# Conditioned attention, expert and MLP layers chained over two sequence slots

A Trainium2 kernel in raw Bass, and a series of changes to it. Each change is traced through the code, then its result is given.

The kernel takes four sequences through a routed-expert layer, five attentions and two MLPs, two sequences (slots) per trip of a two-trip loop. `schedule()` merges both slots' steps into one list, with slot 1 displaced by `SLOT_LAG`, and every engine walks that list through `follow`, running only the step kinds it has handlers for. Besides the two `OUT` tensors, PSUM tiles come from two rings, `BIG` and `SMALL`, of two tiles each; a use waits until the use two places earlier is freed, and full and free semaphores count the uses. In the last attention, `top` makes score tiles, Pool's `chosen` subtracts `e_rest` from `e_all` into `ptop`, and `topT` transposes `ptop` back into a big tile. Units g of that stage are numbered over both slots, and `p_done` counts finished `chosen` calls.

## The inputs

The reference program's inputs, by name, type and shape:

~~~text
x: float32 [4, 256, 128]
cond_1024: float32 [4, 128]
ctx_1024: float32 [4, 256, 128]
L0_xcond_ln_gamma: float32 [128]
L0_xcond_ln_beta: float32 [128]
L0_xcond_Wq: float32 [128, 128]
L0_xcond_Wk: float32 [128, 128]
L0_xcond_Wv: float32 [128, 128]
L0_xcond_router_W: float32 [384, 3]
L0_xcond_router_b: float32 [3]
L0_xcond_e_w1: float32 [3, 384, 256]
L0_xcond_e_b1: float32 [3, 256]
L0_xcond_e_w2: float32 [3, 256, 128]
L0_xcond_e_b2: float32 [3, 128]
L0_xcond_gate_w1: float32 [384, 128]
L0_xcond_gate_b1: float32 [128]
L0_xcond_gate_w2: float32 [128, 128]
L0_xcond_gate_b2: float32 [128]
L0_xcond_out_w: float32 [128, 128]
L0_xcond_out_b: float32 [128]
L1_xcond_Wq: float32 [128, 128]
L1_xcond_bq: float32 [128]
L1_xcond_Wkv: float32 [128, 256]
L1_xcond_bkv: float32 [256]
L1_xcond_Wp: float32 [128, 128]
L1_xcond_bp: float32 [128]
L1_xcond_Wss_q: float32 [128, 256]
L1_xcond_bss_q: float32 [256]
L1_xcond_Wss_kv: float32 [128, 256]
L1_xcond_bss_kv: float32 [256]
L2_xcond_ada_w: float32 [128, 768]
L2_xcond_ada_b: float32 [768]
L2_xcond_qkv_w: float32 [128, 384]
L2_xcond_qkv_b: float32 [384]
L2_xcond_self_o_w: float32 [128, 128]
L2_xcond_self_o_b: float32 [128]
L2_xcond_norm2_g: float32 [128]
L2_xcond_norm2_b: float32 [128]
L2_xcond_q_w: float32 [128, 128]
L2_xcond_q_b: float32 [128]
L2_xcond_kv_w: float32 [128, 256]
L2_xcond_kv_b: float32 [256]
L2_xcond_cross_o_w: float32 [128, 128]
L2_xcond_cross_o_b: float32 [128]
L2_xcond_mlp_w1: float32 [128, 512]
L2_xcond_mlp_b1: float32 [512]
L2_xcond_mlp_w2: float32 [512, 128]
L2_xcond_mlp_b2: float32 [128]
L3_xcond_w_ada: float32 [128, 1152]
L3_xcond_b_ada: float32 [1152]
L3_xcond_w_qkv: float32 [128, 384]
L3_xcond_b_qkv: float32 [384]
L3_xcond_w_so: float32 [128, 128]
L3_xcond_b_so: float32 [128]
L3_xcond_w_q: float32 [128, 128]
L3_xcond_b_q: float32 [128]
L3_xcond_w_kv: float32 [128, 256]
L3_xcond_b_kv: float32 [256]
L3_xcond_w_co: float32 [128, 128]
L3_xcond_b_co: float32 [128]
L3_xcond_w_m1: float32 [128, 1024]
L3_xcond_b_m1: float32 [1024]
L3_xcond_w_m2: float32 [512, 128]
L3_xcond_b_m2: float32 [128]
~~~

## The kernel

This version passes the check below. Parts that the changes do not touch are left out, as marked.

~~~python
from contextlib import ExitStack
import concourse.bass as bass
from concourse import mybir
F32 = mybir.dt.float32
BF16 = mybir.dt.bfloat16
ALU = mybir.AluOpType
ACT = mybir.ActivationFunctionType
AX_X = mybir.AxisListType.X
B, T, C = 4, 256, 128
NT = T // 128
SLOTS = 2
H, D = 16, 8
HP = H // 2
E3, HID0 = 3, 256
HID = 512
WIN, SHIFT = 64, 32
PARTS = 3
BLOCKS = 6
ROWS = BLOCKS * D
ROWSM = ROWS + 2
TURN_LAG = 1
VW = 32
PT_UNITS = 4
CHOSEN_BUFS = 3
SLOT_LAG = 8.0
NEG = -3.0e37
SCALE0 = float(C) ** -0.5
SCALE = float(D) ** -0.5
MATS = {
    "early": [("l0_q", C), ("l0_k", C), ("l0_v", C)],
    "l0": [("l0_router", 3 * E3)] + [(f"l0_w1_{e}_{i}", HID0) for e in range(E3) for i in range(3)]
    + [(f"l0_w2_{e}_{i}", C) for e in range(E3) for i in range(2)]
    + [(f"l0_g1_{i}", C) for i in range(3)] + [("l0_g2", C), ("l0_out", C)],
    "mod": [("mod", 14 * C), ("gate", 5 * C)],
# ... lines 35 to 41 left out
GROUP_AT = {}
# ... lines 43 to 47 left out
MAT_COLS = _n
COLS = ["ln_g", "ln_b"] + [f"mod{i}" for i in range(14)] + [f"anchor{i}" for i in range(7)]
COLS += [f"{x}{a}" for a in range(5) for x in ("bq", "bk")]
COLS += ["n2_g", "n2_b"] + [f"l2_b1_{i}" for i in range(4)] + [f"l3_b1_{i}" for i in range(8)]
COL = {n: i for i, n in enumerate(COLS)}
ROWV = ["router", "e0", "e1", "e2", "g2", "out"] + [f"{x}{a}" for a in range(5) for x in ("bv", "bo")]
ROWV += ["l2_b2", "l3_b2"] + [f"gate{i}" for i in range(5)]
ROW = {n: i for i, n in enumerate(ROWV)}
SC = dict(q=0, kv=1, l2a=2, l2m=3, l3a=4, l3c=5, l3m=6)
SH = {k: v + 7 for k, v in SC.items()}
GATE = dict(l2a=0, l2m=1, l3a=2, l3c=3, l3m=4)
LN_L0, LN_Q, LN_KV, LN_2A, LN_2C, LN_2M, LN_3A, LN_3C, LN_3M = range(9)
EPS = [1e-5, 1e-5, 1e-5, 1e-6, 1e-6, 1e-6, 1e-6, 1e-6, 1e-6]
UPDATES_BEFORE = [0, 1, 0, 2, 3, 4, 5, 6, 7]
A_L1, A_2S, A_2C, A_3W, A_3C = range(5)
NORMS_FOR = [LN_KV, LN_2A, LN_2C, LN_3A, LN_3C]
def sequence_steps():
    def norm(*ns):
        return [(1.0, ("stats", n)) for n in ns] + [(0.8, ("apply", n)) for n in ns] + [(1.0, ("turn", n)) for n in ns]
    def attention(a):
        steps = [(3.5, ("qkv", a)), (3.0, ("stack_write", a)), (3.5, ("stack_read", a))]
        if a == A_3C:
            for j in range(HP + TURN_LAG + 1):
                if j < HP:
                    steps += [(2.5, ("top", j)), (2.5, ("rest", j))]
                if TURN_LAG <= j < HP + TURN_LAG:
                    steps.append((0.5, ("topT", j - TURN_LAG)))
                if j >= TURN_LAG + 1:
                    steps.append((0.5, ("values", a, j - TURN_LAG - 1)))
        elif a == A_3W:
            steps += [(1.8, ("windows", u)) for u in range(2)]
            steps += [(1.0, ("maxT", a)), (2.5, ("max_rows", a))]
            steps += [(1.8, ("windows_T", u)) for u in range(2)]
            steps += [(2.0, ("window_values", h)) for h in range(2)]
        else:
            steps += [(1.2, ("scores", a, j)) for j in range(HP)]
            steps += [(1.0, ("maxT", a)), (2.5, ("max_rows", a))]
            for j in range(HP + 1):
                if j < HP:
                    steps.append((0.5, ("scores_T", a, j)))
                if j >= 1:
                    steps.append((1.7, ("values", a, j - 1)))
        return steps + [(1.5, ("out_natural", a)), (1.0, ("out_turn", a)), (1.5, ("project", a))]
    steps = [(1.0, ("cond",)), (2.0, ("mods",)), (1.0, ("gates",))] + norm(LN_L0)
    steps += [(1.5, ("l0_qkv",)), (2.5, ("l0_scores",)), (1.0, ("l0_normalise",)), (1.2, ("l0_probs_turn",)), (1.2, ("l0_evidence",)),
              (2.0, ("l0_router",)), (1.0, ("l0_router_norm",)), (2.5, ("l0_hidden", 0)), (2.5, ("l0_hidden", 1)),
              (1.5, ("l0_experts",)), (1.5, ("l0_routed_turn",)), (2.5, ("l0_out",))]
    steps += norm(LN_Q, LN_KV) + attention(A_L1)
    steps += norm(LN_2A) + attention(A_2S)
    steps += norm(LN_2C) + attention(A_2C)
    steps += norm(LN_2M) + [(2.0, ("gelu",)), (2.5, ("mlp2",))]
    steps += norm(LN_3A) + attention(A_3W)
    steps += norm(LN_3C) + attention(A_3C)
    steps += norm(LN_3M) + [(2.0, ("swiglu",)), (2.5, ("swiglu_up",)), (2.5, ("mlp3",)), (1.0, ("store",))]
    return steps
def schedule():
    timed = []
    for s in range(SLOTS):
        at = s * SLOT_LAG
        for n, (takes, step) in enumerate(sequence_steps()):
            timed.append((at, s, n, step))
            at += takes
    return [(s, *step) for _, s, _, step in sorted(timed, key=lambda e: e[:3])]
def psum_plan(order):
    big, small = [], []
    for s, kind, *args in order:
        key = (s, kind, *args)
        if kind in ("gates", "l0_hidden", "l0_experts", "scores", "scores_T", "windows", "windows_T", "top", "topT", "out_natural",
                    "gelu", "swiglu", "swiglu_up"):
            big.append(key)
        elif kind in ("mods", "turn", "l0_scores", "l0_probs_turn", "l0_evidence", "l0_router", "l0_routed_turn", "maxT",
                      "out_turn", "project", "mlp2", "mlp3"):
            small.append(key)
        elif kind in ("l0_qkv", "qkv"):
            small.extend([key, (s, "v", *args)])
        elif kind == "l0_out":
            small.extend([(s, "l0_gate"), key])
    return big, small
NBIG, NSMALL = 2, 2
class Ring:
    def __init__(self, keys, size):
        self.size = size
        self.use = {k: n for n, k in enumerate(keys)}
        assert len(self.use) == len(keys)
        self.per_round = [len(range(e, len(keys), size)) for e in range(size)]
    def at(self, key):
        n = self.use[key]
        return n % self.size, n // self.size
def chain_kernel(nc: bass.Bass, ins, out):
    order = schedule()
    big_keys, small_keys = psum_plan(order)
    top_order = [(s, *a) for s, kind, *a in order if kind == "top"]
    top_unit = {key: n for n, key in enumerate(top_order)}
    big_ring, small_ring = Ring(big_keys, NBIG), Ring(small_keys, NSMALL)
    with ExitStack() as ctx:
        def sb(name, shape, dt=F32):
            return ctx.enter_context(nc.sbuf_tensor(name, shape, dt))
        def sem(name):
            return ctx.enter_context(nc.semaphore(name))
        def per_slot_sb(name, shape, dt=F32):
            return [sb(f"{name}{s}", shape, dt) for s in range(SLOTS)]
        W = sb("weights", [128, MAT_COLS])
# ... lines 150 to 179 left out
        V = per_slot_sb("V", [128, NT * H, VW])
        rowmax = per_slot_sb("rowmax", [128, NT, 2, HP])
        negmax = per_slot_sb("negmax", [16, 2, T], BF16)
        PT = per_slot_sb("PT", [128, 2 * PT_UNITS + 2, NT, T])
# ... lines 184 to 195 left out
        OT = [PT[s][:, 8:10].rearrange("p a b t -> p (a b) t") for s in range(SLOTS)]
        p0 = [PT[s][:, 8, :, :] for s in range(SLOTS)]
        p0T = [PT[s][:, 9, :, :] for s in range(SLOTS)]
        NR = len(ROWV) * C
        rowf = PT[0][0:3].rearrange("p a b t -> p (a b t)")[:, 0:NR]
        rowr = PT[1][0:3].rearrange("p a b t -> p (a b t)")[:, 0:NR]
        s1 = sb("s1", [128, 2, 4, T])
        m8 = sb("m8", [128, 2, 2, 4, 8])
        ntop = sb("ntop", [128, 2, 4])
        e_all = sb("e_all", [128, 2, 4, T])
        e_rest = sb("e_rest", [128, 2, 4, T])
        ptop = sb("ptop", [128, CHOSEN_BUFS, 4, T])
        BIG = [ctx.enter_context(nc.psum_tensor(f"big{e}", [128, 2, 512], F32)) for e in range(NBIG)]
        SMALL = [ctx.enter_context(nc.psum_tensor(f"small{e}", [128, 512], F32)) for e in range(NSMALL)]
        OUT = [ctx.enter_context(nc.psum_tensor(f"out{s}", [128, 512], F32)) for s in range(SLOTS)]
        scratch = [nc.dram_tensor(f"parts_scratch{s}", (2, BLOCKS, 128, T), BF16, kind="Internal").ap()
                   for s in range(SLOTS)]
        big_full = [sem(f"big_full{e}") for e in range(NBIG)]
        big_free = [sem(f"big_free{e}") for e in range(NBIG)]
        small_full = [sem(f"small_full{e}") for e in range(NSMALL)]
        small_free = [sem(f"small_free{e}") for e in range(NSMALL)]
# ... lines 217 to 224 left out
        PER_SEQ = dict(
# ... lines 226 to 232 left out
        S = {n: [sem(f"{n}{s}") for s in range(SLOTS)] for n in PER_SEQ}
# ... lines 234 to 236 left out
        CONSTS = 2 + SLOTS + 1
        block = ctx.enter_context(nc.Block())
        def w(name, lo=0, n=None):
            at, width = MAT_AT[name]
            return W[:, at + lo:at + (width if n is None else lo + n)]
        def col(name, n=1):
            return cols[:, COL[name]:COL[name] + n]
        def row(name):
            return rows3[:, ROW[name]:ROW[name] + 1, :].to_broadcast([3, NT, C])
        def of(name, s, it, k):
            assert 0 < k <= PER_SEQ[name], (name, k)
            return S[name][s], it * PER_SEQ[name] + k
        def big_filled(it, key):
            e, k = big_ring.at(key)
            return big_full[e], it * big_ring.per_round[e] + k + 1
        def big_is_free(it, key):
            e, k = big_ring.at(key)
            return big_free[e], it * big_ring.per_round[e] + k + 1
        def small_filled(it, key):
            e, k = small_ring.at(key)
            return small_full[e], it * small_ring.per_round[e] + k + 1
        def small_is_free(it, key):
            e, k = small_ring.at(key)
            return small_free[e], it * small_ring.per_round[e] + k + 1
        def big_taken(it, key):
            f, v = big_is_free(it, key)
            return f, v + 1
        def small_taken(it, key):
            f, v = small_is_free(it, key)
            return f, v + 1
        def tiles(it, free=(), taken=()):
            need = {}
            for keys, extra in ((free, 1), (taken, 2)):
                for key in keys:
                    ring, sems, ready = (small_ring, small_free, "s") if key in small_ring.use else (big_ring, big_free, "b")
                    e, k = ring.at(key)
                    need[ready, e] = max(need.get((ready, e), (0,))[0], k + extra), sems[e], ring.per_round[e]
            return [(f, it * n + k) for k, f, n in need.values()]
        def big(key):
            return BIG[big_ring.at(key)[0]]
        def small(key):
            return SMALL[small_ring.at(key)[0]]
        def big_freed(key):
            return big_free[big_ring.at(key)[0]]
        def small_freed(key):
            return small_free[small_ring.at(key)[0]]
        def big_ready(key):
            return big_full[big_ring.at(key)[0]]
        def small_ready(key):
            return small_full[small_ring.at(key)[0]]
        def nat(ap):
            return ap[:, 0:T].rearrange("p (t c) -> p t c", t=NT)
        def follow(it, steps):
            for s, kind, *args in order:
                if kind in steps:
                    steps[kind](s, it, *args)
# ... lines 293 to 298 left out
            def load_inputs(s, it):
                b = it * SLOTS + s
                sp.dma_start(x[s][:, :, :], ins["x"][bass.ds(b, 1)].rearrange("b (t p) c -> p (b t) c", p=128)).then_inc(S["loaded"][s], 16)
                sp.dma_start(cond[s][:, :], ins["condT"][bass.ds(b, 1)].rearrange("b p o -> p (b o)")).then_inc(S["loaded"][s], 16)
                sp.dma_start(cT[s][:, :], ins["ctxT"][bass.ds(b, 1)].rearrange("b p t -> p (b t)")).then_inc(S["loaded"][s], 16)
                sp.dma_start(cx[s][:, :, :], ins["ctx"][bass.ds(b, 1)].rearrange("b (t p) c -> p (b t) c", p=128)).then_inc(S["loaded"][s], 16)
# ... lines 305 to 329 left out
            def store(s, it):
                sp.wait_ge(*of("x_updated", s, it, 8))
                sp.sem_inc(passed["sp"], 1)
                sp.dma_start(out[bass.ds(it * SLOTS + s, 1)].rearrange("b (t p) c -> p (b t) c", p=128), x[s][:, :, :]).then_inc(S["stored"][s], 16)
# ... lines 334 to 341 left out
        def _(pe):
            def turn(key, s, src, it, taken=()):
                for t in tiles(it, free=[key], taken=taken):
                    pe.wait_ge(*t)
                for t in range(NT):
                    mm = pe.transpose(small(key)[:, t * 128:(t + 1) * 128], src(t), ident[:, :])
                mm.then_inc(small_ready(key), 1)
            def bias_rows(dst, name, ones, start=True):
                return pe.matmul(dst, ones[:, :], row(name), start=start, stop=False, skip_group_check=True)
            def natural(key, it, terms, name, ones=None, taken=()):
                for t in tiles(it, free=[key], taken=taken):
                    pe.wait_ge(*t)
                dst = small(key)
                bias_rows(nat(dst), name, ones3 if ones is None else ones)
                for t in range(NT):
                    for i, (a, m) in enumerate(terms):
                        mm = pe.matmul(dst[:, t * 128:(t + 1) * 128], a[:, t * 128:(t + 1) * 128], m, start=False,
                                       stop=(i == len(terms) - 1), skip_group_check=True)
                mm.then_inc(small_ready(key), 1)
            def mods(s, it):
                key = (s, "mods")
                pe.wait_ge(*of("silu_step", s, it, 2))
# ... lines 364 to 374 left out
                for bank, lo, n in ((0, 0, 2), (1, 2, 3)):
                    dst = big(key)[:, bank, 0:n * C]
                    pe.matmul(dst, ones3[:, :], rows3[:, ROW["gate0"] + lo:ROW["gate0"] + lo + n, :], start=True, stop=False, skip_group_check=True)
                    mm = pe.matmul(dst, siluB[s][:, :], w("gate", lo * C, n * C), start=False, stop=True, skip_group_check=True)
                mm.then_inc(big_ready(key), 1)
            def norm_turn(s, it, n):
                pe.wait_ge(*of("xn_done", s, it, n + 1))
                turn((s, "turn", n), s, lambda t: xn[s][:, n % 2, t, :], it)
            def l0_qkv(s, it):
                key = (s, "l0_qkv")
                for t in tiles(it, free=[key], taken=[(s, "turn", LN_L0)]):
                    pe.wait_ge(*t)
                pe.matmul(small(key)[:, 0:T], w("l0_q"), hT[s][:, :], start=True, stop=True)
                pe.matmul(small(key)[:, T:2 * T], w("l0_k"), cT[s][:, :], start=True, stop=True).then_inc(small_ready(key), 1)
                key = (s, "v")
                pe.wait_ge(*small_is_free(it, key))
                for t in range(NT):
                    mm = pe.matmul(small(key)[:, t * C:(t + 1) * C], cT[s][:, t * 128:(t + 1) * 128], w("l0_v"), start=True, stop=True)
                mm.then_inc(small_ready(key), 1)
            def l0_scores(s, it):
                key = (s, "l0_scores")
                for t in tiles(it, free=[key], taken=[(s, "l0_qkv")]):
# ... lines 397 to 399 left out
                mm.then_inc(small_ready(key), 1)
            def l0_probs_turn(s, it):
                key = (s, "l0_probs_turn")
                pe.wait_ge(*of("softmax0_step", s, it, 4))
# ... lines 404 to 407 left out
                mm.then_inc(small_ready(key), 1)
            def l0_evidence(s, it):
                key = (s, "l0_evidence")
                for t in tiles(it, free=[key], taken=[(s, "v"), (s, "l0_probs_turn")]):
# ... lines 412 to 447 left out
                                           start=False, stop=(c == 1), skip_group_check=True)
                mm.then_inc(big_ready(key), 1)
            def l0_routed_turn(s, it):
                pe.wait_ge(*big_taken(it, (s, "l0_experts")))
                turn((s, "l0_routed_turn"), s, lambda t: upd[s][:, t, :], it)
            def l0_out(s, it):
                natural((s, "l0_gate"), it, [(hid[s][:, 6, :], w("l0_g2"))], "g2", twos3)
                natural((s, "l0_out"), it, [(oT[s], w("l0_out"))], "out", taken=[(s, "l0_routed_turn")])
            def qkv(s, it, a):
                kv = {A_L1: kvT, A_2S: hT, A_2C: cT, A_3W: hT, A_3C: cT}[a][s]
                key = (s, "qkv", a)
                norms = [(s, "turn", NORMS_FOR[a])] + [(s, "turn", LN_Q)] * (a == A_L1)
                for t in tiles(it, free=[key], taken=norms):
                    pe.wait_ge(*t)
                pe.matmul(small(key)[:, 0:T], w(f"q{a}"), hT[s][:, :], start=True, stop=True)
                pe.matmul(small(key)[:, T:2 * T], w(f"k{a}"), kv[:, :], start=True, stop=True).then_inc(small_ready(key), 1)
                natural((s, "v", a), it, [(kv, w(f"v{a}"))], f"bv{a}")
            def scores(s, it, a, j):
                key = (s, "scores", a, j)
                if j == 0:
                    pe.wait_ge(*of("stacked", s, it, 64 * (a + 1)))
                pe.wait_ge(*big_is_free(it, key))
                for t in range(NT):
                    for p in range(2):
                        r = slice(64 * p, 64 * p + ROWS)
                        mm = pe.matmul(big(key)[:, p, t * T:(t + 1) * T], Qs[s][r, j, t * 128:(t + 1) * 128], Ks[s][r, j, :], start=True, stop=True)
                mm.then_inc(big_ready(key), 1)
            def scores_T(s, it, a, j):
                key = (s, "scores_T", a, j)
                if j == 0:
                    pe.wait_ge(*of("maxrow_loaded", s, it, 64 * (a + 1)))
                pe.wait_ge(*big_is_free(it, key))
                for k in range(NT):
                    for p in range(2):
                        r = slice(64 * p, 64 * p + ROWSM)
                        mm = pe.matmul(big(key)[:, p, k * T:(k + 1) * T], Ks[s][r, j, k * 128:(k + 1) * 128], Qs[s][r, j, :], start=True, stop=True)
                mm.then_inc(big_ready(key), 1)
            def window_scores(s, it, key, turned):
                u = key[2]
                if u == 0:
                    pe.wait_ge(*(of("maxrow_loaded", s, it, 64 * (A_3W + 1)) if turned else of("stacked", s, it, 64 * (A_3W + 1))))
                pe.wait_ge(*big_is_free(it, key))
                pe.sem_inc(passed["pe"], 1)
                for i in range(4):
                    for wdw in range(T // WIN):
                        for p in range(2):
                            r = slice(64 * p, 64 * p + (ROWSM if turned else ROWS))
                            q = Qs[s][r, 4 * u + i, wdw * WIN:(wdw + 1) * WIN]
                            k = Ks[s][r, 4 * u + i, wdw * WIN:(wdw + 1) * WIN]
                            c0 = ((wdw // 2) * 4 + i) * WIN
                            dst = big(key)[64 * (wdw % 2):64 * (wdw % 2) + 64, p, c0:c0 + WIN]
                            mm = pe.matmul(dst, k if turned else q, q if turned else k, start=True, stop=True)
                mm.then_inc(big_ready(key), 1)
            def windows(s, it, u):
                window_scores(s, it, (s, "windows", u), False)
            def windows_T(s, it, u):
                window_scores(s, it, (s, "windows_T", u), True)
# ... lines 505 to 538 left out
                    for t in range(NT):
                        lo, b0 = (h // 4) * 128 + t * WIN, (t * 4 + i % 4) * WIN
                        mm = pe.matmul(OUT[s][q4:q4 + VW, lo:lo + WIN], V[s][r, t * H + h, :], probs[:, b0:b0 + WIN], start=True, stop=True)
                mm.then_inc(S["out_full"][s], 1)
            def top(s, it, j):
                key = (s, "top", j)
                if j == 0:
                    pe.wait_ge(*of("stacked", s, it, 64 * (A_3C + 1)))
                pe.wait_ge(*big_is_free(it, key))
                for t in range(NT):
                    for p in range(2):
                        r = slice(64 * p, 64 * p + ROWS)
                        mm = pe.matmul(big(key)[:, p, t * T:(t + 1) * T], Qs[s][r, j, t * 128:(t + 1) * 128], Ks[s][r, j, :], start=True, stop=True)
                mm.then_inc(big_ready(key), 1)
            def top_turn(s, it, j):
                key, g = (s, "topT", j), top_unit[s, j]
                pe.wait_ge(p_done, it * (SLOTS * HP) + g + 1)
                pe.wait_ge(*big_is_free(it, key))
                for p in range(2):
                    for k in range(NT):
                        for t in range(NT):
                            c0 = k * T + t * 128
                            mm = pe.transpose(big(key)[:, p, c0:c0 + 128], ptop[:, g % CHOSEN_BUFS, 2 * p + t, k * 128:(k + 1) * 128], ident[:, :])
                mm.then_inc(big_ready(key), 1)
            def out_natural(s, it, a):
                key = (s, "out_natural", a)
                pe.wait_ge(*of("out_free", s, it, 2 * a + 2))
                pe.wait_ge(*big_is_free(it, key))
                for g in range(H // 4):
                    for t in range(NT):
                        mm = pe.transpose(big(key)[:, t, g * 128:(g + 1) * 128], OT[s][:, g, t * 128:(t + 1) * 128], ident[:, :])
                mm.then_inc(big_ready(key), 1)
            def out_turn(s, it, a):
                pe.wait_ge(*big_taken(it, (s, "out_natural", a)))
                turn((s, "out_turn", a), s, lambda t: on[s][:, t, :], it)
            def project(s, it, a):
                natural((s, "project", a), it, [(oT[s], w(f"o{a}"))], f"bo{a}", taken=[(s, "out_turn", a)])
            def hidden(s, it, key, n, mat, lo):
                pe.wait_ge(*small_taken(it, (s, "turn", n)))
                pe.wait_ge(*big_is_free(it, key))
                for i in range(4):
                    mm = pe.matmul(big(key)[:, i // 2, (i % 2) * T:(i % 2 + 1) * T], w(mat, lo + i * C, C), hT[s][:, :], start=True, stop=True)
                mm.then_inc(big_ready(key), 1)
            def gelu_hidden(s, it):
                hidden(s, it, (s, "gelu"), LN_2M, "l2_w1", 0)
            def swiglu_gate(s, it):
                hidden(s, it, (s, "swiglu"), LN_3M, "l3_w1", 0)
            def swiglu_up(s, it):
                hidden(s, it, (s, "swiglu_up"), LN_3M, "l3_w1", HID)
            def mlp_out(s, it, key, done, mat, name, ones):
                pe.wait_ge(*big_taken(it, done))
                natural(key, it, [(hid[s][:, i, :], w(mat, i * C, C)) for i in range(4)], name, ones)
            def mlp2(s, it):
                mlp_out(s, it, (s, "mlp2"), (s, "gelu"), "l2_w2", "l2_b2", ones3)
            def mlp3(s, it):
                mlp_out(s, it, (s, "mlp3"), (s, "swiglu_up"), "l3_w2", "l3_b2", twos3)
            pe.wait_ge(ident_loaded, 16)
            pe.wait_ge(rows_split, 1)
            pe.wait_ge(const_set, CONSTS)
            for g in MATS:
                pe.wait_ge(group_loaded[g], 16)
            with pe.Fori(0, B // SLOTS) as it:
                follow(it, dict(
# ... lines 602 to 608 left out
        def _(act):
            def tanh_cond(s, it):
                act.wait_ge(*of("loaded", s, it, 64))
                nc.scalar.activation(tc_[s][:, :], cond[s][:, :], ACT.Tanh, scale=0.5).then_inc(S["tanh_cond"][s], 1)
            def gates_out(s, it):
                key = (s, "gates")
                act.wait_ge(*big_filled(it, key))
                nc.scalar.copy(gates[s][:, 0:2, :].rearrange("p g c -> p (g c)"), big(key)[:, 0, 0:2 * C])
                nc.scalar.copy(gates[s][:, 2:5, :].rearrange("p g c -> p (g c)"), big(key)[:, 1, 0:3 * C]).then_inc(big_freed(key), 1)
            def take(s, it, key, dst, src):
                act.wait_ge(*small_filled(it, key))
                nc.scalar.copy(dst, src).then_inc(small_freed(key), 1)
# ... lines 621 to 643 left out
            def l0_router_exp(s, it):
                act.wait_ge(*small_taken(it, (s, "l0_router")))
                nc.scalar.activation(rl[s][:, :, :], rl[s][:, :, :], ACT.Exp).then_inc(S["router_exp"][s], 1)
# ... lines 647 to 656 left out
            def l0_gate_tanh(s, it):
                key = (s, "l0_gate")
                act.wait_ge(*small_filled(it, key))
                nc.scalar.activation(th[s][:, 7, :], small(key)[:, 0:T], ACT.Tanh, scale=0.25).then_inc(small_freed(key), 1)
# ... lines 661 to 673 left out
            def window_probabilities(s, it, u):
                key = (s, "windows_T", u)
                act.wait_ge(*big_filled(it, key))
                nc.scalar.activation(PT[s][:, 2 * u:2 * u + 2].rearrange("p a b t -> p a (b t)"), big(key)[:, :, :], ACT.Exp,
                                     scale=SCALE).then_inc(big_freed(key), 1)
# ... lines 679 to 684 left out
            def window_half_out(s, it, half):
                act.wait_ge(*of("out_full", s, it, 2 * A_3W + half + 1))
                dst = OT[s][:, :, :].rearrange("p g (t w q) -> p (g t) w q", t=NT, w=2)[:, :, half, :]
                nc.scalar.copy(dst, OUT[s][:, :].rearrange("p (g q) -> p g q", q=WIN)).then_inc(S["out_free"][s], 1)
# ... lines 689 to 712 left out
            def chosen_out(s, it, j):
                key, c = (s, "topT", j), 2 * (j % PT_UNITS)
                act.wait_ge(*big_filled(it, key))
                nc.scalar.copy(PT[s][:, c:c + 2].rearrange("p a b t -> p a (b t)"), big(key)[:, :, :]).then_inc(big_freed(key), 1)
            def gelu(s, it):
                key = (s, "gelu")
                act.wait_ge(*big_filled(it, key))
                for i in range(4):
                    last = nc.scalar.activation(hid[s][:, i, :], big(key)[:, i // 2, (i % 2) * T:(i % 2 + 1) * T], ACT.Gelu_apprx_tanh,
                                                bias=col(f"l2_b1_{i}"))
                last.then_inc(big_freed(key), 1)
            def swiglu_tanh(s, it):
                key = (s, "swiglu")
                act.wait_ge(*big_filled(it, key))
                for i in range(4):
                    last = nc.scalar.activation(th[s][:, i, :], big(key)[:, i // 2, (i % 2) * T:(i % 2 + 1) * T], ACT.Tanh,
                                                scale=0.5, bias=half_b[:, i:i + 1])
                last.then_inc(S["tanh3_done"][s], 1)
            def l0_values_out(s, it):
                key = (s, "l0_qkv")
                take(s, it, key, qk0[s][:, :, :].rearrange("p a t -> p (a t)"), small(key)[:, :])
                key = (s, "v")
                take(s, it, key, upd[s][:, :, :], nat(small(key)))
            def l0_probs_out(s, it):
                key = (s, "l0_probs_turn")
                take(s, it, key, p0T[s][:, :, :].rearrange("p k t -> p (k t)"), small(key)[:, :])
            def l0_evidence_out(s, it):
                key = (s, "l0_evidence")
                take(s, it, key, kvT[s][:, :], small(key)[:, 0:T])
            def l0_routed_out(s, it):
                key = (s, "l0_routed_turn")
                take(s, it, key, oT[s][:, :], small(key)[:, 0:T])
            for g in MATS:
                lo = GROUP_AT[g]
                n = sum(c for _, c in MATS[g])
                act.dma_start(W[:, lo:lo + n], ins["mats"][:, lo:lo + n]).then_inc(group_loaded[g], 16)
            act.wait_ge(cols_loaded, 16)
            act.wait_ge(const_set, CONSTS)
            with act.Fori(0, B // SLOTS) as it:
                follow(it, dict(
                    cond=tanh_cond, gates=gates_out, turn=norm_out, l0_qkv=l0_values_out, l0_scores=l0_exp, l0_probs_turn=l0_probs_out,
                    l0_evidence=l0_evidence_out, l0_router=l0_router_exp, l0_hidden=l0_tanh, l0_routed_turn=l0_routed_out,
                    l0_out=l0_gate_tanh, qkv=first_parts, scores_T=probabilities, windows_T=window_probabilities,
                    values=half_out, window_values=window_half_out, top=top_exp, rest=rest_exp, topT=chosen_out,
                    out_turn=output_out, gelu=gelu, swiglu=swiglu_tanh))
        @block.vector
        def _(dve):
            def cond_silu(s, it):
                dve.wait_ge(*of("tanh_cond", s, it, 1))
                nc.vector.scalar_tensor_tensor(out=silu[s][:, :], in0=tc_[s][:, :], scalar=1.0, in1=cond[s][:, :],
                                               op0=ALU.add, op1=ALU.mult).then_inc(S["silu_step"][s], 1)
                dve.wait_ge(*of("silu_step", s, it, 1))
                nc.vector.tensor_scalar(silu[s][:, :], silu[s][:, :], 0.5, None, ALU.mult).then_inc(S["silu_step"][s], 1)
                nc.vector.tensor_copy(condB[s][:, :], cond[s][:, 0:1].to_broadcast([128, 128])).then_inc(S["silu_step"][s], 1)
                dve.wait_ge(*of("silu_step", s, it, 2))
                nc.vector.tensor_copy(siluB[s][:, :], silu[s][:, 0:1].to_broadcast([128, 128])).then_inc(S["silu_step"][s], 1)
            def mods_out(s, it):
                key = (s, "mods")
                dve.wait_ge(*small_filled(it, key))
                nc.vector.tensor_tensor(mod[s][:, :], small(key)[:, 0:21], col("mod0", 21), ALU.add).then_inc(small_freed(key), 1)
                dve.wait_ge(*small_taken(it, key))
                nc.vector.tensor_scalar(mod[s][:, 0:7], mod[s][:, 0:7], 1.0, None, ALU.add).then_inc(S["mod_step"][s], 1)
                nc.vector.tensor_scalar(half_anchor[s][:, :], mod[s][:, 14:21], 0.5, None, ALU.mult).then_inc(S["mod_step"][s], 1)
            def norm_stats(s, it, n):
                src = cx if n == LN_KV else x
# ... lines 778 to 780 left out
                    dve.wait_ge(*of("x_updated", s, it, UPDATES_BEFORE[n]))
                for t in range(NT):
                    last = nc.vector.bn_stats(stats[s][:, n % 2, t, :], src[s][:, t, :])
                last.then_inc(S["bn_done"][s], 1)
                dve.wait_ge(*of("bn_done", s, it, n + 1))
                dve.sem_inc(passed["dve"], 1)
                for t in range(NT):
                    last = nc.vector.bn_aggr(mv[s][:, n % 2, t, :], stats[s][:, n % 2, t, :])
                last.then_inc(S["mv_done"][s], 1)
            def norm_apply(s, it, n):
                src = cx if n == LN_KV else x
                dve.wait_ge(*of("rstd_done", s, it, n + 1))
                for t in range(NT):
                    last = nc.vector.tensor_scalar(xn[s][:, n % 2, t, :], src[s][:, t, :], mv[s][:, n % 2, t, 0:1],
                                                   rstd[s][:, n % 2, t:t + 1], ALU.subtract, ALU.mult)
                last.then_inc(S["xn_done"][s], 1)
            def l0_max(s, it):
                key = (s, "l0_scores")
                dve.wait_ge(*small_filled(it, key))
                nc.vector.tensor_reduce(m0[s][:, :], small(key)[:, :].rearrange("p (t k) -> p t k", t=NT), AX_X, ALU.max)\
                    .then_inc(S["softmax0_step"][s], 1)
                dve.wait_ge(*of("softmax0_step", s, it, 1))
                nc.vector.tensor_scalar(nm0[s][:, :], m0[s][:, :], -SCALE0, None, ALU.mult).then_inc(S["softmax0_step"][s], 1)
            def l0_normalise(s, it):
                dve.wait_ge(*small_taken(it, (s, "l0_scores")))
                nc.vector.reciprocal(m0[s][:, :], z0[s][:, :]).then_inc(S["softmax0_step"][s], 1)
                dve.wait_ge(*of("softmax0_step", s, it, 3))
# ... lines 808 to 818 left out
            def l0_router_norm(s, it):
                dve.wait_ge(*of("router_exp", s, it, 1))
                nc.vector.tensor_reduce(rm[s][:, :], rl[s][:, :, :], AX_X, ALU.add).then_inc(S["router_step"][s], 1)
                dve.wait_ge(*of("router_step", s, it, 2))
                nc.vector.reciprocal(rm[s][:, :], rm[s][:, :]).then_inc(S["router_step"][s], 1)
# ... lines 824 to 838 left out
            def l0_route(s, it):
# ... lines 840 to 842 left out
                for e in range(E3):
                    if e:
                        dve.wait_ge(*of("routed_step", s, it, e))
                    for t in range(NT):
# ... lines 847 to 849 left out
                        else:
                            last = nc.vector.scalar_tensor_tensor(out=upd[s][:, t, :], in0=src, scalar=prob, in1=upd[s][:, t, :],
                                                                  op0=ALU.mult, op1=ALU.add)
                    last.then_inc(S["routed_step"][s] if e < E3 - 1 else big_freed(key), 1)
            def l0_update(s, it):
                key = (s, "l0_out")
                dve.wait_ge(*small_taken(it, (s, "l0_gate")))
                dve.wait_ge(*small_filled(it, key))
                nc.vector.scalar_tensor_tensor(out=upd[s][:, :, :], in0=th[s][:, 7, :].rearrange("p (t c) -> p t c", t=NT), scalar=1.0,
                                               in1=nat(small(key)), op0=ALU.add, op1=ALU.mult).then_inc(small_freed(key), 1)
                dve.wait_ge(*small_taken(it, key))
                nc.vector.scalar_tensor_tensor(out=x[s][:, :, :], in0=upd[s][:, :, :], scalar=0.5, in1=x[s][:, :, :],
                                               op0=ALU.mult, op1=ALU.add).then_inc(S["x_updated"][s], 1)
            def update(s, it, key, gate=None, factor=1.0):
                dve.wait_ge(*small_filled(it, key))
                if gate is None:
                    nc.vector.tensor_tensor(upd[s][:, :, :], nat(small(key)), x[s][:, :, :], ALU.add).then_inc(small_freed(key), 1)
                    dve.wait_ge(*small_taken(it, key))
                    nc.vector.tensor_copy(x[s][:, :, :], upd[s][:, :, :]).then_inc(S["x_updated"][s], 1)
                else:
                    g = GATE[gate]
                    nc.vector.scalar_tensor_tensor(out=upd[s][:, :, :], in0=nat(small(key)), scalar=factor,
                                                   in1=gates[s][:, g:g + 1, :].to_broadcast([128, NT, C]),
                                                   op0=ALU.mult, op1=ALU.mult).then_inc(small_freed(key), 1)
                    dve.wait_ge(*small_taken(it, key))
                    nc.vector.tensor_tensor(x[s][:, :, :], upd[s][:, :, :], x[s][:, :, :], ALU.add).then_inc(S["x_updated"][s], 1)
            def residues(s, it, a):
                key = (s, "qkv", a)
                dve.wait_ge(*of("part1_done", s, it, a + 1))
                for i, b in enumerate((f"bq{a}", f"bk{a}")):
                    last = nc.vector.scalar_tensor_tensor(out=resid[s][:, i, :], in0=small(key)[:, i * T:(i + 1) * T], scalar=col(b),
                                                          in1=parts[s][:, 0, i, :], op0=ALU.add, op1=ALU.subtract)
                last.then_inc(small_freed(key), 1)
            def window_maxima(s, it, u):
                key = (s, "windows", u)
                dve.wait_ge(*big_filled(it, key))
                for p in range(2):
                    last = nc.vector.tensor_reduce(rowmax[s][:, :, p, 4 * u:4 * u + 4],
                                                   big(key)[:, p, :].rearrange("q (w i k) -> q w i k", w=NT, k=WIN), AX_X, ALU.max)
                last.then_inc(big_freed(key), 1)
            def maxima(s, it, a, j):
                key = (s, "scores", a, j)
                dve.wait_ge(*big_filled(it, key))
                nc.vector.tensor_reduce(rowmax[s][:, :, :, j].rearrange("q t p -> q p t"),
                                        big(key)[:, :, :].rearrange("q p (t k) -> q p t k", t=NT), AX_X, ALU.max)\
                    .then_inc(big_freed(key), 1)
            def minus_maxima(s, it, a):
                key = (s, "maxT", a)
                dve.wait_ge(*small_filled(it, key))
                nc.vector.tensor_scalar(negmax[s][:, 0, :], small(key)[0:16, 0:T], -1.0, None, ALU.mult).then_inc(S["negmax_step"][s], 1)
                dve.wait_ge(*of("negmax_step", s, it, a + 1))
                nc.vector.scalar_tensor_tensor(out=negmax[s][:, 1, :], in0=small(key)[0:16, 0:T], scalar=-1.0, in1=negmax[s][:, 0, :],
                                               op0=ALU.mult, op1=ALU.subtract).then_inc(small_freed(key), 1)
            def normalise(s, it, a):
                key = (s, "out_natural", a)
                dve.wait_ge(*big_filled(it, key))
                o = big(key)[:, :, :].rearrange("p t (h d) -> p t h d", d=VW)
                den = rden[s][:, :].rearrange("p (t h) -> p t h", t=NT)
# ... lines 908 to 913 left out
            def top_16(s, it, j):
# ... lines 915 to 917 left out
                done = it * (SLOTS * HP * 4) + 4 * g
                dve.wait_ge(*big_filled(it, key))
                dve.sem_inc(passed["dve"], 1)
                for i in range(4):
# ... lines 922 to 957 left out
            def project_out(s, it, a):
                update(s, it, (s, "project", a), {A_2S: "l2a", A_3W: "l3a", A_3C: "l3c"}.get(a))
            def mlp2_out(s, it):
                update(s, it, (s, "mlp2"), "l2m")
            def mlp3_out(s, it):
                update(s, it, (s, "mlp3"), "l3m", 0.5)
# ... lines 964 to 973 left out
            dve.wait_ge(cols_loaded, 16)
            nc.vector.tensor_scalar(half_b[:, :], col("l3_b1_0", 4), 0.5, None, ALU.mult).then_inc(const_set, 1)
            dve.wait_ge(rows_loaded, 16)
            dve.wait_ge(mask_loaded, 16)
# ... lines 978 to 996 left out
        def _(pool):
            def inverse_root(s, it, n):
                pool.wait_ge(*of("mv_done", s, it, n + 1))
                pool.sem_inc(passed["pool"], 1)
                nc.gpsimd.tensor_scalar(ve[s][:, n % 2, :], mv[s][:, n % 2, :, 1], EPS[n], None, ALU.add).then_inc(S["ve_done"][s], 1)
                pool.wait_ge(*of("ve_done", s, it, n + 1))
                nc.gpsimd.tensor_tensor(rstd[s][:, n % 2, :], ve[s][:, n % 2, :], minus_half[:, :], ALU.pow).then_inc(S["rstd_done"][s], 1)
            def further_parts(s, it, a):
                pool.wait_ge(*small_taken(it, (s, "qkv", a)))
                pool.sem_inc(passed["pool"], 1)
                nc.gpsimd.tensor_copy(parts[s][:, 1, :, :], resid[s][:, :, :]).then_inc(S["part2_done"][s], 1)
                pool.wait_ge(*of("part2_done", s, it, a + 1))
                nc.gpsimd.tensor_tensor(parts[s][:, 2, :, :], resid[s][:, :, :], parts[s][:, 1, :, :], ALU.subtract)\
                    .then_inc(S["parts_done"][s], 1)
            def chosen(s, it, j):
                g = top_unit[s, j]
                pool.wait_ge(e_done, it * (SLOTS * HP) + g + 1)
                if g >= CHOSEN_BUFS:
                    t, i = top_order[g - CHOSEN_BUFS]
                    pool.wait_ge(*big_filled(it, (t, "topT", i)))
                nc.gpsimd.tensor_tensor(ptop[:, g % CHOSEN_BUFS, :, :], e_all[:, g % 2, :, :], e_rest[:, g % 2, :, :], ALU.subtract)\
                    .then_inc(p_done, 1)
            nc.gpsimd.memset(minus_half[:, :], -0.5).then_inc(pool_const, 1)
            pool.wait_ge(pool_const, 1)
            with pool.Fori(0, B // SLOTS) as it:
                follow(it, dict(stats=inverse_root, qkv=further_parts, rest=chosen))
def kernel(**inputs):
    import numpy as np
    import concourse.bacc as bacc
    from concourse.bass_utils import run_bass_kernel_spmd
# ... lines 1027 to 1031 left out
    def thirds(m, i):
        return m[..., i * C:(i + 1) * C]
# ... lines 1034 to 1044 left out
    def by_rows(m):
        return np.concatenate([m[i * C:(i + 1) * C] for i in range(m.shape[0] // C)], axis=1)
# ... lines 1047 to 1087 left out
    ins = {n: nc.dram_tensor(f"in_{n}", v.shape, mybir.dt.from_np(v.dtype), kind="ExternalInput").ap() for n, v in arrays.items()}
    out = nc.dram_tensor("out", (B, T, C), F32, kind="ExternalOutput").ap()
# ... lines 1090 to 1093 left out
~~~

## The check

Each version is built for the chip and then run in the instruction-level simulator with its race detector on. The run must end, and the outputs must be finite and agree with the reference within bounds. A version can fail by a data race (a PSUM bank conflict among them), a semaphore race, a deadlock, NaN or inf, wrong values, a read of memory that it has not written, or a refusal by the build. The simulator fills memory that was never written with NaN and refuses most reads of bytes that still belong to an earlier tile.

## Change 1, to the kernel above

~~~diff
--- before.py
+++ after.py
@@ -18,11 +18,10 @@
 BLOCKS = 6
 ROWS = BLOCKS * D
 ROWSM = ROWS + 2
-TURN_LAG = 1
+TURN_LAG = 2
 VW = 32
 PT_UNITS = 4
-CHOSEN_BUFS = 3
-SLOT_LAG = 8.0
+SLOT_LAG = 27.0
 NEG = -3.0e37
 SCALE0 = float(C) ** -0.5
 SCALE = float(D) ** -0.5
@@ -136,8 +135,7 @@
 def chain_kernel(nc: bass.Bass, ins, out):
     order = schedule()
     big_keys, small_keys = psum_plan(order)
-    top_order = [(s, *a) for s, kind, *a in order if kind == "top"]
-    top_unit = {key: n for n, key in enumerate(top_order)}
+    top_unit = {key: n for n, key in enumerate((s, *a) for s, kind, *a in order if kind == "top")}
     big_ring, small_ring = Ring(big_keys, NBIG), Ring(small_keys, NSMALL)
     with ExitStack() as ctx:
         def sb(name, shape, dt=F32):
@@ -204,7 +202,7 @@
         ntop = sb("ntop", [128, 2, 4])
         e_all = sb("e_all", [128, 2, 4, T])
         e_rest = sb("e_rest", [128, 2, 4, T])
-        ptop = sb("ptop", [128, CHOSEN_BUFS, 4, T])
+        ptop = sb("ptop", [128, 2, 4, T])
         BIG = [ctx.enter_context(nc.psum_tensor(f"big{e}", [128, 2, 512], F32)) for e in range(NBIG)]
         SMALL = [ctx.enter_context(nc.psum_tensor(f"small{e}", [128, 512], F32)) for e in range(NSMALL)]
         OUT = [ctx.enter_context(nc.psum_tensor(f"out{s}", [128, 512], F32)) for s in range(SLOTS)]
@@ -467,9 +465,9 @@
                 if j == 0:
                     pe.wait_ge(*of("stacked", s, it, 64 * (a + 1)))
                 pe.wait_ge(*big_is_free(it, key))
-                for t in range(NT):
-                    for p in range(2):
-                        r = slice(64 * p, 64 * p + ROWS)
+                for p in range(2):
+                    r = slice(64 * p, 64 * p + ROWS)
+                    for t in range(NT):
                         mm = pe.matmul(big(key)[:, p, t * T:(t + 1) * T], Qs[s][r, j, t * 128:(t + 1) * 128], Ks[s][r, j, :], start=True, stop=True)
                 mm.then_inc(big_ready(key), 1)
             def scores_T(s, it, a, j):
@@ -477,9 +475,9 @@
                 if j == 0:
                     pe.wait_ge(*of("maxrow_loaded", s, it, 64 * (a + 1)))
                 pe.wait_ge(*big_is_free(it, key))
-                for k in range(NT):
-                    for p in range(2):
-                        r = slice(64 * p, 64 * p + ROWSM)
+                for p in range(2):
+                    r = slice(64 * p, 64 * p + ROWSM)
+                    for k in range(NT):
                         mm = pe.matmul(big(key)[:, p, k * T:(k + 1) * T], Ks[s][r, j, k * 128:(k + 1) * 128], Qs[s][r, j, :], start=True, stop=True)
                 mm.then_inc(big_ready(key), 1)
             def window_scores(s, it, key, turned):
@@ -488,10 +486,10 @@
                     pe.wait_ge(*(of("maxrow_loaded", s, it, 64 * (A_3W + 1)) if turned else of("stacked", s, it, 64 * (A_3W + 1))))
                 pe.wait_ge(*big_is_free(it, key))
                 pe.sem_inc(passed["pe"], 1)
-                for i in range(4):
-                    for wdw in range(T // WIN):
-                        for p in range(2):
-                            r = slice(64 * p, 64 * p + (ROWSM if turned else ROWS))
+                for p in range(2):
+                    r = slice(64 * p, 64 * p + (ROWSM if turned else ROWS))
+                    for i in range(4):
+                        for wdw in range(T // WIN):
                             q = Qs[s][r, 4 * u + i, wdw * WIN:(wdw + 1) * WIN]
                             k = Ks[s][r, 4 * u + i, wdw * WIN:(wdw + 1) * WIN]
                             c0 = ((wdw // 2) * 4 + i) * WIN
@@ -545,9 +543,9 @@
                 if j == 0:
                     pe.wait_ge(*of("stacked", s, it, 64 * (A_3C + 1)))
                 pe.wait_ge(*big_is_free(it, key))
-                for t in range(NT):
-                    for p in range(2):
-                        r = slice(64 * p, 64 * p + ROWS)
+                for p in range(2):
+                    r = slice(64 * p, 64 * p + ROWS)
+                    for t in range(NT):
                         mm = pe.matmul(big(key)[:, p, t * T:(t + 1) * T], Qs[s][r, j, t * 128:(t + 1) * 128], Ks[s][r, j, :], start=True, stop=True)
                 mm.then_inc(big_ready(key), 1)
             def top_turn(s, it, j):
@@ -558,7 +556,7 @@
                     for k in range(NT):
                         for t in range(NT):
                             c0 = k * T + t * 128
-                            mm = pe.transpose(big(key)[:, p, c0:c0 + 128], ptop[:, g % CHOSEN_BUFS, 2 * p + t, k * 128:(k + 1) * 128], ident[:, :])
+                            mm = pe.transpose(big(key)[:, p, c0:c0 + 128], ptop[:, g % 2, 2 * p + t, k * 128:(k + 1) * 128], ident[:, :])
                 mm.then_inc(big_ready(key), 1)
             def out_natural(s, it, a):
                 key = (s, "out_natural", a)
@@ -1011,10 +1009,10 @@
             def chosen(s, it, j):
                 g = top_unit[s, j]
                 pool.wait_ge(e_done, it * (SLOTS * HP) + g + 1)
-                if g >= CHOSEN_BUFS:
-                    t, i = top_order[g - CHOSEN_BUFS]
-                    pool.wait_ge(*big_filled(it, (t, "topT", i)))
-                nc.gpsimd.tensor_tensor(ptop[:, g % CHOSEN_BUFS, :, :], e_all[:, g % 2, :, :], e_rest[:, g % 2, :, :], ALU.subtract)\
+                if g >= 2:
+                    before = next(key for key, n in top_unit.items() if n == g - 2)
+                    pool.wait_ge(*big_filled(it, (before[0], "topT", before[1])))
+                nc.gpsimd.tensor_tensor(ptop[:, g % 2, :, :], e_all[:, g % 2, :, :], e_rest[:, g % 2, :, :], ALU.subtract)\
                     .then_inc(p_done, 1)
             nc.gpsimd.memset(minus_half[:, :], -0.5).then_inc(pool_const, 1)
             pool.wait_ge(pool_const, 1)
~~~

The change raises TURN_LAG to 2 and SLOT_LAG to 27, cuts ptop from three buffers to two, and makes the row-half loop outermost in four score functions. Two things are to be checked: whether every topT that chosen waits for can be issued and filled without needing that chosen's own p_done, and whether ptop[:, g % 2] is rewritten only after top_turn has read it.

With `TURN_LAG = 2`, step j lists top j, rest j, then topT j - 2, and slot 1 runs 27.0 behind. Units 0 to 4 are slot 0's tops 0 to 4; then the slots alternate, so slot 1's top 0 is unit 5 and slot 0's top 5 and top 6 are units 6 and 8. The big ring's uses 134, 135 and 136 are unit 8, unit 9 and slot 0's topT 4. With `NBIG = 2`, topT 4 takes unit 8's tile, `BIG[0]`.

Pool's `chosen` for unit 6 waits until the topT of unit 4, slot 0's topT 4, is filled. PE holds that topT until unit 8's scores have left the tile. Their exponentials go to `e_all` entry 8 % 2 = 0, which `chosen` 6 still has to read; its `p_done` count 7 marks that read. `chosen` 6 needs topT 4, topT 4 needs unit 8's tile, and the tile needs `chosen` 6.

Within a trip, a `ptop` entry is rewritten only after `big_filled` of the topT two units back, counted on its last transpose; units 0 and 1 of the next trip need scores that PE makes after this trip's transposes, so the buffer is safe. The circle has no exit and the run stops.

Verdict: it deadlocks.

Result: the version deadlocked.

~~~text
DeadlockException: Deadlock detected!
simulate(): machine quiescent with 45 timeline(s) still parked — deadlock:
  core 0 I-2471: parked on DeviceAcquire { device: Engine { engine: PE, component: WAIT_STAGE }, role: OTHER, parts: DeviceParts { mask: 65535, mode: 0 } }
  core 0 I-2471: parked on SemWait { wait: SyncWait { sync_type: semaphore, id: 102, ant_name: Some("big_free0"), wait_mode: sem_ge_reg, wait_value: None, wait_reg: Some("PE_tmp_2468") }, receive_overhead_ns: 29 }
  core 0 I-2472: parked on DeviceAcquire { device: Engine { engine: PE, component: WAIT_STAGE }, role: OTHER, parts: DeviceParts { mask: 65535, mode: 0 } }
  core 0 I-2473: parked on DeviceAcquire { device: Engine { engine: PE, component: WAIT_STAGE }, role: OTHER, parts: DeviceParts { mask: 65535, mode: 0 } }
[cut]
~~~

## Change 2, to the kernel above

This one passes the check and is taken as given; later changes start from it.

~~~diff
--- before.py
+++ after.py
@@ -22,7 +22,7 @@
 VW = 32
 PT_UNITS = 4
 CHOSEN_BUFS = 3
-SLOT_LAG = 8.0
+SLOT_LAG = 27.0
 NEG = -3.0e37
 SCALE0 = float(C) ** -0.5
 SCALE = float(D) ** -0.5
@@ -381,6 +381,7 @@
                 pe.wait_ge(*of("xn_done", s, it, n + 1))
                 turn((s, "turn", n), s, lambda t: xn[s][:, n % 2, t, :], it)
             def l0_qkv(s, it):
+                pe.wait_ge(group_loaded["early"], 16)
                 key = (s, "l0_qkv")
                 for t in tiles(it, free=[key], taken=[(s, "turn", LN_L0)]):
                     pe.wait_ge(*t)
@@ -454,6 +455,7 @@
                 natural((s, "l0_gate"), it, [(hid[s][:, 6, :], w("l0_g2"))], "g2", twos3)
                 natural((s, "l0_out"), it, [(oT[s], w("l0_out"))], "out", taken=[(s, "l0_routed_turn")])
             def qkv(s, it, a):
+                pe.wait_ge(group_loaded["l1" if a == A_L1 else "l2" if a in (A_2S, A_2C) else "l3"], 16)
                 kv = {A_L1: kvT, A_2S: hT, A_2C: cT, A_3W: hT, A_3C: cT}[a][s]
                 key = (s, "qkv", a)
                 norms = [(s, "turn", NORMS_FOR[a])] + [(s, "turn", LN_Q)] * (a == A_L1)
@@ -477,9 +479,9 @@
                 if j == 0:
                     pe.wait_ge(*of("maxrow_loaded", s, it, 64 * (a + 1)))
                 pe.wait_ge(*big_is_free(it, key))
-                for k in range(NT):
-                    for p in range(2):
-                        r = slice(64 * p, 64 * p + ROWSM)
+                for p in range(2):
+                    r = slice(64 * p, 64 * p + ROWSM)
+                    for k in range(NT):
                         mm = pe.matmul(big(key)[:, p, k * T:(k + 1) * T], Ks[s][r, j, k * 128:(k + 1) * 128], Qs[s][r, j, :], start=True, stop=True)
                 mm.then_inc(big_ready(key), 1)
             def window_scores(s, it, key, turned):
@@ -488,10 +490,10 @@
                     pe.wait_ge(*(of("maxrow_loaded", s, it, 64 * (A_3W + 1)) if turned else of("stacked", s, it, 64 * (A_3W + 1))))
                 pe.wait_ge(*big_is_free(it, key))
                 pe.sem_inc(passed["pe"], 1)
-                for i in range(4):
-                    for wdw in range(T // WIN):
-                        for p in range(2):
-                            r = slice(64 * p, 64 * p + (ROWSM if turned else ROWS))
+                for p in range(2):
+                    r = slice(64 * p, 64 * p + (ROWSM if turned else ROWS))
+                    for i in range(4):
+                        for wdw in range(T // WIN):
                             q = Qs[s][r, 4 * u + i, wdw * WIN:(wdw + 1) * WIN]
                             k = Ks[s][r, 4 * u + i, wdw * WIN:(wdw + 1) * WIN]
                             c0 = ((wdw // 2) * 4 + i) * WIN
@@ -545,9 +547,9 @@
                 if j == 0:
                     pe.wait_ge(*of("stacked", s, it, 64 * (A_3C + 1)))
                 pe.wait_ge(*big_is_free(it, key))
-                for t in range(NT):
-                    for p in range(2):
-                        r = slice(64 * p, 64 * p + ROWS)
+                for p in range(2):
+                    r = slice(64 * p, 64 * p + ROWS)
+                    for t in range(NT):
                         mm = pe.matmul(big(key)[:, p, t * T:(t + 1) * T], Qs[s][r, j, t * 128:(t + 1) * 128], Ks[s][r, j, :], start=True, stop=True)
                 mm.then_inc(big_ready(key), 1)
             def top_turn(s, it, j):
~~~

## Change 3, on top of change 2

~~~diff
--- before.py
+++ after.py
@@ -136,8 +136,7 @@
 def chain_kernel(nc: bass.Bass, ins, out):
     order = schedule()
     big_keys, small_keys = psum_plan(order)
-    top_order = [(s, *a) for s, kind, *a in order if kind == "top"]
-    top_unit = {key: n for n, key in enumerate(top_order)}
+    top_unit = {key: n for n, key in enumerate((s, *a) for s, kind, *a in order if kind == "top")}
     big_ring, small_ring = Ring(big_keys, NBIG), Ring(small_keys, NSMALL)
     with ExitStack() as ctx:
         def sb(name, shape, dt=F32):
@@ -204,7 +203,7 @@
         ntop = sb("ntop", [128, 2, 4])
         e_all = sb("e_all", [128, 2, 4, T])
         e_rest = sb("e_rest", [128, 2, 4, T])
-        ptop = sb("ptop", [128, CHOSEN_BUFS, 4, T])
+        ptop = sb("ptop", [128, 2, 4, T])
         BIG = [ctx.enter_context(nc.psum_tensor(f"big{e}", [128, 2, 512], F32)) for e in range(NBIG)]
         SMALL = [ctx.enter_context(nc.psum_tensor(f"small{e}", [128, 512], F32)) for e in range(NSMALL)]
         OUT = [ctx.enter_context(nc.psum_tensor(f"out{s}", [128, 512], F32)) for s in range(SLOTS)]
@@ -381,7 +380,6 @@
                 pe.wait_ge(*of("xn_done", s, it, n + 1))
                 turn((s, "turn", n), s, lambda t: xn[s][:, n % 2, t, :], it)
             def l0_qkv(s, it):
-                pe.wait_ge(group_loaded["early"], 16)
                 key = (s, "l0_qkv")
                 for t in tiles(it, free=[key], taken=[(s, "turn", LN_L0)]):
                     pe.wait_ge(*t)
@@ -455,7 +453,6 @@
                 natural((s, "l0_gate"), it, [(hid[s][:, 6, :], w("l0_g2"))], "g2", twos3)
                 natural((s, "l0_out"), it, [(oT[s], w("l0_out"))], "out", taken=[(s, "l0_routed_turn")])
             def qkv(s, it, a):
-                pe.wait_ge(group_loaded["l1" if a == A_L1 else "l2" if a in (A_2S, A_2C) else "l3"], 16)
                 kv = {A_L1: kvT, A_2S: hT, A_2C: cT, A_3W: hT, A_3C: cT}[a][s]
                 key = (s, "qkv", a)
                 norms = [(s, "turn", NORMS_FOR[a])] + [(s, "turn", LN_Q)] * (a == A_L1)
@@ -469,9 +466,9 @@
                 if j == 0:
                     pe.wait_ge(*of("stacked", s, it, 64 * (a + 1)))
                 pe.wait_ge(*big_is_free(it, key))
-                for t in range(NT):
-                    for p in range(2):
-                        r = slice(64 * p, 64 * p + ROWS)
+                for p in range(2):
+                    r = slice(64 * p, 64 * p + ROWS)
+                    for t in range(NT):
                         mm = pe.matmul(big(key)[:, p, t * T:(t + 1) * T], Qs[s][r, j, t * 128:(t + 1) * 128], Ks[s][r, j, :], start=True, stop=True)
                 mm.then_inc(big_ready(key), 1)
             def scores_T(s, it, a, j):
@@ -560,7 +557,7 @@
                     for k in range(NT):
                         for t in range(NT):
                             c0 = k * T + t * 128
-                            mm = pe.transpose(big(key)[:, p, c0:c0 + 128], ptop[:, g % CHOSEN_BUFS, 2 * p + t, k * 128:(k + 1) * 128], ident[:, :])
+                            mm = pe.transpose(big(key)[:, p, c0:c0 + 128], ptop[:, g % 2, 2 * p + t, k * 128:(k + 1) * 128], ident[:, :])
                 mm.then_inc(big_ready(key), 1)
             def out_natural(s, it, a):
                 key = (s, "out_natural", a)
@@ -1013,10 +1010,10 @@
             def chosen(s, it, j):
                 g = top_unit[s, j]
                 pool.wait_ge(e_done, it * (SLOTS * HP) + g + 1)
-                if g >= CHOSEN_BUFS:
-                    t, i = top_order[g - CHOSEN_BUFS]
-                    pool.wait_ge(*big_filled(it, (t, "topT", i)))
-                nc.gpsimd.tensor_tensor(ptop[:, g % CHOSEN_BUFS, :, :], e_all[:, g % 2, :, :], e_rest[:, g % 2, :, :], ALU.subtract)\
+                if g >= 2:
+                    before = next(key for key, n in top_unit.items() if n == g - 2)
+                    pool.wait_ge(*big_filled(it, (before[0], "topT", before[1])))
+                nc.gpsimd.tensor_tensor(ptop[:, g % 2, :, :], e_all[:, g % 2, :, :], e_rest[:, g % 2, :, :], ALU.subtract)\
                     .then_inc(p_done, 1)
             nc.gpsimd.memset(minus_half[:, :], -0.5).then_inc(pool_const, 1)
             pool.wait_ge(pool_const, 1)
~~~

The change cuts ptop to two buffers with chosen waiting two units back, removes the group_loaded waits in l0_qkv and qkv, and reorders the loops in scores. Two things are to be checked: whether the topT two units back always fills without needing the waiting chosen's p_done, and whether the waits before the PE loop cover every weight that l0_qkv and qkv read.

With `TURN_LAG = 1`, topT j - 1 follows rest j. From unit 4 the big uses run: tops 4 and 5, topT of 3, tops 6 and 7, topT of 4, top 8, topT of 5, top 9, topT of 6, top 10, topT of 7, top 11, topT of 8, topT of 10. Each takes the tile used two places back: topT of 4 takes unit 6's, top 9 takes unit 8's. Up to the topT of unit g - 2, no tile wait reaches past unit g, and unit g's entry `e_all[:, g % 2, :, :]` needs only `chosen` g - 2. The `p_done` waits on the way stop at `chosen` g - 1. A topT tile is emptied by `chosen_out`, which waits only for `big_filled`. No `chosen` is needed before its own wait is met. That wait is for the last transpose out of the `ptop` entry it rewrites; units 0 and 1 of the next trip need scores that PE makes after this trip's transposes.

ACT loads every group of `W` with one DMA that adds 16 to `group_loaded[g]`. PE runs `for g in MATS:` with `pe.wait_ge(group_loaded[g], 16)` before its loop, so all weights have landed before `l0_qkv` or `qkv`. In `scores` the same four slices are written, and the matmul for p = 1, t = 1 still comes last.

Verdict: it passes the check.

Result: the version passed the check.

## Change 4, on top of change 2

~~~diff
--- before.py
+++ after.py
@@ -381,7 +381,6 @@
                 pe.wait_ge(*of("xn_done", s, it, n + 1))
                 turn((s, "turn", n), s, lambda t: xn[s][:, n % 2, t, :], it)
             def l0_qkv(s, it):
-                pe.wait_ge(group_loaded["early"], 16)
                 key = (s, "l0_qkv")
                 for t in tiles(it, free=[key], taken=[(s, "turn", LN_L0)]):
                     pe.wait_ge(*t)
@@ -455,7 +454,6 @@
                 natural((s, "l0_gate"), it, [(hid[s][:, 6, :], w("l0_g2"))], "g2", twos3)
                 natural((s, "l0_out"), it, [(oT[s], w("l0_out"))], "out", taken=[(s, "l0_routed_turn")])
             def qkv(s, it, a):
-                pe.wait_ge(group_loaded["l1" if a == A_L1 else "l2" if a in (A_2S, A_2C) else "l3"], 16)
                 kv = {A_L1: kvT, A_2S: hT, A_2C: cT, A_3W: hT, A_3C: cT}[a][s]
                 key = (s, "qkv", a)
                 norms = [(s, "turn", NORMS_FOR[a])] + [(s, "turn", LN_Q)] * (a == A_L1)
@@ -469,9 +467,9 @@
                 if j == 0:
                     pe.wait_ge(*of("stacked", s, it, 64 * (a + 1)))
                 pe.wait_ge(*big_is_free(it, key))
-                for t in range(NT):
-                    for p in range(2):
-                        r = slice(64 * p, 64 * p + ROWS)
+                for p in range(2):
+                    r = slice(64 * p, 64 * p + ROWS)
+                    for t in range(NT):
                         mm = pe.matmul(big(key)[:, p, t * T:(t + 1) * T], Qs[s][r, j, t * 128:(t + 1) * 128], Ks[s][r, j, :], start=True, stop=True)
                 mm.then_inc(big_ready(key), 1)
             def scores_T(s, it, a, j):
~~~

The change removes the group_loaded waits inside l0_qkv and qkv and makes the row-half loop outermost in scores. Two things are to be checked: whether the group_loaded waits ahead of the PE loop cover every part of W that l0_qkv and qkv read, and whether big_ready in scores still rises only after all four matmuls have written their own slices of the tile.

ACT fills `W` with one `act.dma_start` per group, each adding 16 to its own `group_loaded[g]`. Before `pe.Fori`, PE runs `for g in MATS:` with `pe.wait_ge(group_loaded[g], 16)`, so it enters the loop with every group counted in full. The Trainium skill page "DMA: Bandwidth & Descriptors" states that the full 16 means that all the data has landed. `w("l0_q")`, `w(f"q{a}")` and the two functions' other reads through `w` are slices of that same `W`; the removed waits asked for counts already passed.

In `scores` the destination is `big(key)[:, p, t * T:(t + 1) * T]`: p picks one 512-column bank and t one half of 256 columns, so the four matmuls write four separate slices. Each has `start=True, stop=True`; the second in a bank clears status bits and leaves the first's data. The last matmul is p = 1, t = 1 in either nesting, and it carries `then_inc(big_ready(key), 1)`. The page "TensorE: Matmul & The Clock Gate" has MATMULs complete in program order, so `maxima` sees all four slices.

Verdict: it passes the check.

Result: the version passed the check.
